# A change to a kernel

A Trainium2 kernel in raw Bass. Each change is traced through the code before it is run; then its result is given, and at the end why.

## The inputs

From the reference program:

~~~python
kernel_name = 'mk_audio_tower_d2_tok_audfeat768_r4_a84fa1'
~~~

The reference program's inputs, by name, type and shape:

~~~text
x: float32 [16, 256, 192]
L0_tok_w: float32 [192, 1]
L0_tok_b: float32 [1]
L0_attn_Wq: float32 [192, 192]
L0_attn_bq: float32 [192]
L0_attn_Wk: float32 [192, 192]
L0_attn_bk: float32 [192]
L0_attn_Wv: float32 [192, 192]
L0_attn_bv: float32 [192]
L0_attn_Wo: float32 [192, 192]
L0_attn_bo: float32 [192]
L0_attn_ws: float32 [16]
L0_attn_bs: float32 [1]
L0_ffn_W1: float32 [768, 192]
L0_ffn_b1: float32 [768]
L0_ffn_W2: float32 [192, 768]
L0_ffn_b2: float32 [192]
L0_ffn_s_gelu: float32 []
L0_ffn_s_out: float32 []
L1_attn_Wq: float32 [192, 192]
L1_attn_bq: float32 [192]
L1_attn_Wk: float32 [192, 192]
L1_attn_bk: float32 [192]
L1_attn_Wv: float32 [192, 192]
L1_attn_bv: float32 [192]
L1_attn_Wo: float32 [192, 192]
L1_attn_bo: float32 [192]
L1_ffn_W1: float32 [16, 192, 192]
L1_ffn_b1: float32 [16, 192]
L1_ffn_W2: float32 [16, 192, 192]
L1_ffn_b2: float32 [16, 192]
L1_ffn_Wg: float32 [16, 192]
L1_ffn_bg: float32 [16]
~~~

## The kernel

This version passes the check below. Parts that the changes do not touch are left out, as marked.

~~~python
from contextlib import ExitStack
import concourse.bass as bass
from concourse import mybir
F32 = mybir.dt.float32
BF16 = mybir.dt.bfloat16
I32 = mybir.dt.int32
U32 = mybir.dt.uint32
U8 = mybir.dt.uint8
ALU = mybir.AluOpType
ACT = mybir.ActivationFunctionType
AX = mybir.AxisListType
RMAX = bass.bass_isa.ReduceOp.max
B, N, D = 16, 256, 192
KEEP = int(round(N * 0.7))
TA = 128
TB = KEEP - TA
TILES = ((0, TA), (1, TB))
HEADS, HD = 12, 16
DA, DB = 128, D - 128
SLOTS = B + 2
ROWS = 2 * SLOTS
UA = KEEP
UB = (KEEP + 1) // 2
UNITS = UA + UB
UG = 16
GROUPS = -(-UNITS // UG)
BODY = 2 * GROUPS
DVE_UNITS = 10
CHUNK = 4
CHUNKS = -(-GROUPS // CHUNK)
PT_COLS = GROUPS * 128
VC = HD + 1
EPS = 1e-5
HID = 4 * D
HT = HID // 128
HW = HT * KEEP
C2 = 1.4426950408889634
ROUNDS = HEADS // 4
PAIRS = HEADS // 2
EXPERTS = 16
XT = (B * KEEP + EXPERTS * 127) // 128
MAGIC = 1.5 * 2.0 ** 23
def build(nc, I, out):
    ctx = ExitStack()
    with ctx:
        def sb(name, shape, dt=F32):
            return ctx.enter_context(nc.sbuf_tensor(name, shape, dt))
        def ps(name):
            return ctx.enter_context(nc.psum_tensor(name, [128, 512], F32))
        def sem(name):
            return ctx.enter_context(nc.semaphore(name))
        resid = sb("resid", [128, SLOTS, 2, D])
# ... lines 53 to 63 left out
        def carve(shape):
            size = 1
            for n in shape[1:]:
                size *= n
            a = shared[0:shape[0], carved[0]:carved[0] + size]
            carved[0] += size
            if len(shape) == 2:
                return a
            names = "abc"[:len(shape) - 1]
            dims = {c: n for c, n in zip(names[1:], shape[2:])}
            return a.rearrange(f"p ({' '.join(names)}) -> p {' '.join(names)}", **dims)
# ... lines 75 to 130 left out
        psum = ctx.enter_context(nc.psum_tensor("psum", [128, 8 * 512], F32))
        bank_k0, bank_k1, bank_s0, bank_s1, bank_pta, bank_ptb, bank_pre, bank_out = (
            psum[:, 512 * n:512 * n + 512] for n in range(8))
# ... lines 134 to 139 left out
        ctx1 = work[:, 2 * B * D + 16 * KEEP:2 * B * D + 19 * KEEP]
# ... lines 141 to 147 left out
        KE = 2 * B * EXPERTS
# ... lines 149 to 176 left out
        xs_dram = nc.dram_tensor("xs_dram", (XT * 128, D), F32, kind="Internal").ap()
        ys_dram = nc.dram_tensor("ys_dram", (XT * 128, D), F32, kind="Internal").ap()
# ... lines 179 to 194 left out
        xqT = [[sb(f"xqT{n}a", [DA, KEEP], BF16), sb(f"xqT{n}b", [DB, KEEP], BF16)] for n in range(2)]
# ... lines 196 to 203 left out
        scores_dram = nc.dram_tensor("scores_dram", (2 * B, 128), F32, kind="Internal").ap()
# ... lines 205 to 276 left out
        xqT_psum = sem("xqT_psum")
        xqT_ready = sem("xqT_ready")
        qkv_psum = sem("qkv_psum")
        qkv_out = sem("qkv_out")
# ... lines 281 to 287 left out
        pair_pt = sem("pair_pt")
        ctx1_psum = sem("ctx1_psum")
        ctx1_out = sem("ctx1_out")
# ... lines 291 to 293 left out
        proj1_psum = sem("proj1_psum")
        added1 = sem("added1")
# ... lines 296 to 321 left out
        def units(g):
            return min(UG, UNITS - g * UG)
        def parts(g, lo, hi):
            hi = min(hi, units(g))
            cut = min(max(UA - g * UG, lo), hi)
            return [(h, a, e) for h, a, e in ((0, lo, cut), (1, cut, hi)) if e > a]
        def sums(eng, dst, k, q, g, lo, hi):
            for h, a, e in parts(g, lo, hi):
                ins = eng.tensor_tensor(
                    dst[:, a * KEEP:e * KEEP].rearrange("p (u s) -> p u s", s=KEEP),
                    k[:, h * KEEP:(h + 1) * KEEP].unsqueeze(1).to_broadcast([128, e - a, KEEP]),
                    q[:, g * UG + a:g * UG + e].unsqueeze(2).to_broadcast([128, e - a, KEEP]), ALU.add)
            return ins
        def staged(eng, step, lags, count=B):
            ahead, behind = lags
            first = max(4, behind + behind % 2)
            last = count - ahead - (count - ahead) % 2
            for i in range(first):
                step(i, i % 2)
            with eng.Fori(first // 2, last // 2) as j:
                for par in range(2):
                    step(2 * j + par, par)
            for i in range(last, count + behind):
                step(i, i % 2)
        def real(b, count=B):
            return not isinstance(b, int) or 0 <= b < count
        def need(eng, sem, value):
            if not isinstance(value, int) or value > 0:
                eng.wait_ge(sem, value)
        @block.sync
        def _(sp):
# ... lines 353 to 386 left out
            sp.dma_start(wg[1][DB:DB + 1, :], I["L1_ffn_bg"].rearrange("(o d) -> o d", o=1)).then_inc(e_loaded, 16)
            sp.wait_ge(added1, 2 * B)
            for dst, wt, bias in ((ew1, "L1_ffn_W1T", "L1_ffn_b1"), (ew2, "L1_ffn_W2T", "L1_ffn_b2")):
                for r, (lo, hi) in enumerate(((0, DA), (DA, D))):
# ... lines 391 to 394 left out
            def expert_step(i, par):
                if real(i, XT):
                    need(sp, exT_psum, i - 1)
                    sp.dma_start(xs[par][:, :], xs_dram[bass.ds(128 * i, 128), :]).then_inc(xs_loaded[par], 16)
                if real(i - 4, XT):
                    sp.wait_ge(ey_ready, i - 3)
                    sp.dma_start(ys_dram[bass.ds(128 * (i - 4), 128), :], ey[par][:, :]).then_inc(ys_stored[par], 16)
            staged(sp, expert_step, (0, 4), XT)
            for b in range(B):
                sp.wait_ge(summed, b + 1)
                for t, rows in TILES:
                    sp.dma_start(out[b, t * TA:t * TA + rows, :], resid[0:rows, b + 1, t, :]).then_inc(stored, 16)
            sp.wait_ge(stored, 16 * 2 * B)
        @block.gpsimd
        def _(pool):
            step = [0]
            def chain(ins):
                step[0] += 1
                ins.then_inc(const_step, 1)
                pool.wait_ge(const_step, step[0])
# ... lines 415 to 445 left out
            def pool_sums(b, par, g):
                n = b * GROUPS + g
                if g == 0:
                    pool.wait_ge(q_ready, b + 1)
                    pool.wait_ge(k_ready, b + 1)
                pool.wait_ge(tanh_done, n + 1)
                sums(pool, args[(par * GROUPS + g) % 2], k_sb[par], q_cols[par], g, DVE_UNITS, UG).then_inc(args_pool, 1)
# ... lines 453 to 460 left out
            def chain1(ins):
                at[0] += 1
                ins.then_inc(w1_step, 1)
                pool.wait_ge(w1_step, at[0])
# ... lines 465 to 485 left out
            for t, rows in TILES:
                r = resid[0:rows, 1:B + 1, t, :]
                pool.tensor_tensor(r, r, bo1[0:rows, :].unsqueeze(1).to_broadcast([rows, B, D]), ALU.add).then_inc(bo_added, 1)
            pool.wait_ge(added1, 2 * B)
            pool.memset(lower[:, :], 1.0)
            pool.memset(ones[:, :], 1.0)
# ... lines 492 to 523 left out
        def _(act):
# ... lines 525 to 556 left out
            def exps(n, slot):
                act.wait_ge(smax_done, n + 1)
                act.wait_ge(turned, n + 1)
                act.activation(p_sb[slot][:, :], s_sb[slot][:, :], ACT.Exp, bias=s_min[slot][:, :],
                               scale=-1.0).then_inc(exp_done, 1)
# ... lines 562 to 577 left out
            def ffn_step(i, par):
                if real(i + 1):
# ... lines 580 to 582 left out
                    x = fx[1 - par]
                    act.activation(x[0][:, :], bank_pre[:, 0:KEEP], ACT.Copy)
                    act.activation(x[1][:, :], bank_pre[0:DB, KEEP:2 * KEEP], ACT.Copy).then_inc(f_xT_ready, 1)
                if real(i):
                    if not isinstance(i, int) or i >= 2:
# ... lines 588 to 595 left out
            ffn_step(-1, 1)
            staged(act, ffn_step, (1, 0))
            act.wait_ge(var_ready, 3)
            act.activation(std[:, :], var[:, :], ACT.Sqrt).then_inc(std_ready, 1)
            act.preload_act_table_set("exp_and_others")
            def attn1_step(b, par):
                for u in range(PAIRS):
                    n, slot = PAIRS * b + u, u % 2
                    m = n - 2
                    if real(m, PAIRS * B):
                        uu, pp = ((u - 2), par) if u >= 2 else (u - 2 + PAIRS, 1 - par)
                        act.wait_ge(pair_turned, m + 1)
                        cols = slice(2 * uu * KEEP, 2 * uu * KEEP + 2 * KEEP)
                        act.activation(pt1[pp][0][:, cols], bank_pt[0][:, 0:2 * KEEP], ACT.Copy)
                        act.activation(pt1[pp][1][0:TB, cols], bank_pt[1][0:TB, 0:2 * KEEP], ACT.Copy).then_inc(pair_pt, 1)
                    if real(n, PAIRS * B):
                        act.wait_ge(pair_neg, n + 1)
                        need(act, pair_clipped, n - 1)
                        for e in range(2):
                            for t in range(2):
                                c = 2 * e + t
                                ins = act.activation(y1[slot][:, c * KEEP:(c + 1) * KEEP], pair_banks[slot][:, e, t, :],
                                                     ACT.Identity, bias=pneg[slot][:, c:c + 1], scale=C2 * 2.0 ** 23)
                        ins.then_inc(pair_scaled, 1)
                    if u == 3 and real(b + 1):
                        k_out(b + 1, 1 - par)
            def k_out(c, par):
                act.wait_ge(qkv_psum, 4 * c + 2)
                for r in range(2):
                    ins = act.activation(k1[par][:, r, :], bank_pre[:, r * KEEP:(r + 1) * KEEP],
                                         ACT.Identity, bias=bqk1[1][:, r:r + 1], scale=x_scale[:, :])
                ins.then_inc(qkv_out, 1)
            act.wait_ge(x3_step, 2)
            k_out(0, 0)
            staged(act, attn1_step, (1, 1))
            act.wait_ge(var_ready, 4)
            act.activation(std[:, :], var[:, :], ACT.Sqrt).then_inc(std_ready, 1)
            act.preload_act_table(ACT.Gelu)
            act.wait_ge(e_consts, 4)
            def gate_step(i, par):
                act.wait_ge(gxT_psum, i + 1)
                need(act, gate_psum, i - 1)
                act.activation(gxT[par][0][:, :], bank_k[par][:, 0:KEEP], ACT.Copy)
                act.activation(gxT[par][1][0:DB, :], bank_k[par][0:DB, KEEP:2 * KEEP], ACT.Copy).then_inc(gxT_ready, 1)
            staged(act, gate_step, (0, 0))
            def expert_step(i, par):
                if real(i - 1, XT):
                    act.wait_ge(eh_psum, i)
                    need(act, ehT_psum, i - 2)
                    act.activation(eh[1 - par][:, :], bank_s[1 - par][:, 0:D], ACT.Gelu).then_inc(eh_ready, 1)
                if real(i - 3, XT):
                    act.wait_ge(ey_psum, i - 2)
                    if real(i - 5, XT):
                        act.wait_ge(ys_stored[1 - par], 8 * (i - 6 + par) + 16)
                    act.activation(ey[1 - par][:, :], out_banks[1 - par][:, 0:D], ACT.Copy).then_inc(ey_ready, 1)
            staged(act, expert_step, (0, 5), XT)
        @block.vector
        def _(dve):
            for part in (resid[:, 0, :, :], resid[:, SLOTS - 1, :, :], stats[:, :, :], mean[:, :], rstd[:, :],
                         q_cols[0][:, :], q_cols[1][:, :], v_sb[0][:, :, :, :], v_sb[1][:, :, :, :],
                         xT[1][DB:DB + 1, :], ctxT[1][DB:DB + 1, :],
# ... lines 657 to 662 left out
            for k in range(2 * B):
                ins = dve.tensor_tensor_reduce(x_prod[:, k, :], x_all[:, k, :], tok_w[:, :], 1.0, 0.0,
                                               ALU.mult, ALU.add, tok_score[:, k:k + 1])
            ins.then_inc(dots_done, 1)
            dve.wait_ge(dots_done, 1)
            dve.tensor_scalar(tok_score[:, :], tok_score[:, :], tok_b[:, :], None, ALU.add).then_inc(scores_ready, 1)
            dve.wait_ge(consts, 1)
            dve.tensor_scalar(ws_place[:, :, :], ws_place[:, :, :], ws_col[:, :], -1.0, ALU.mult, ALU.mult).then_inc(ws_ready, 1)
            dve.tensor_scalar(bs_neg[:, :], bs_neg[:, :], -1.0, None, ALU.mult).then_inc(ws_ready, 1)
            dve.wait_ge(ws_ready, 2)
            dve.wait_ge(scoresT_psum, 1)
            dve.tensor_copy(tok_rowsT[:, :], bank_out[0:2 * B, 0:128]).then_inc(scoresT_ready, 1)
            dve.wait_ge(rows_loaded, 16 * 4)
            with dve.Fori(0, B) as b:
                for t in range(2):
# ... lines 678 to 685 left out
                    dve.wait_ge(compared, 4 * b + 2 * t + 2)
            dve.tensor_tensor(rank[:, :], above[:, :], ties[:, :], ALU.add).then_inc(rank_ready, 1)
            dve.wait_ge(rank_ready, 1)
            with dve.Fori(0, B // 2) as i:
                for par in range(2):
# ... lines 691 to 695 left out
                    ins.then_inc(onehot_ready, 1)
            def tile_stats(slot):
                for t, rows in TILES:
                    ins = dve.bn_stats(stats[0:rows, 2 * slot + t, :], resid[0:rows, slot, t, :])
                return ins
            with dve.Fori(0, B) as b:
                dve.wait_ge(resid_ready, b + 3)
                tile_stats(b + 1).then_inc(stats_done, 1)
            steps = [0]
            def link(ins):
                steps[0] += 1
                ins.then_inc(ln_step, 1)
                dve.wait_ge(ln_step, steps[0])
            def finish_stats(n):
                mE, mO, vE, vO = (stats[:, :, c] for c in (1, 4, 2, 5))
                dve.tensor_tensor(mean[:, :], mE, mO, ALU.add)
                dve.tensor_tensor(diff[:, :], mE, mO, ALU.subtract)
                link(dve.tensor_tensor(var[:, :], vE, vO, ALU.add))
                dve.tensor_scalar(mean[:, :], mean[:, :], 0.5, None, ALU.mult)
                dve.tensor_scalar(var[:, :], var[:, :], 1.0 / D, EPS, ALU.mult, ALU.add)
                link(dve.scalar_tensor_tensor(diff[:, :], diff[:, :], 0.25, diff[:, :], ALU.mult, ALU.mult))
                dve.tensor_tensor(var[:, :], var[:, :], diff[:, :], ALU.add).then_inc(var_ready, 1)
                dve.wait_ge(std_ready, n)
                link(dve.reciprocal(rstd[:, :], std[:, :]))
                link(dve.tensor_tensor(newt[:, :], rstd[:, :], rstd[:, :], ALU.mult))
                link(dve.tensor_tensor(newt[:, :], newt[:, :], var[:, :], ALU.mult))
                link(dve.tensor_scalar(newt[:, :], newt[:, :], -0.5, 1.5, ALU.mult, ALU.add))
                link(dve.tensor_tensor(rstd[:, :], rstd[:, :], newt[:, :], ALU.mult))
            dve.wait_ge(stats_done, B)
            finish_stats(1)
            def normalise(slot):
                for t, rows in TILES:
                    k = 2 * slot + t
                    ins = dve.tensor_scalar(normed[0:rows, t, :], resid[0:rows, slot, t, :],
                                            mean[0:rows, bass.ds(k, 1)], rstd[0:rows, bass.ds(k, 1)],
                                            ALU.subtract, ALU.mult)
                return ins
            def pre_norm(c):
                normalise(c + 1).then_inc(normed_ready, 1)
            def pre_xT(c):
                dve.wait_ge(xT_psum, c + 1)
                dve.tensor_copy(xT[0][:, :], bank_pre[:, 0:KEEP])
                dve.tensor_copy(xT[1][0:DB, :], bank_pre[0:DB, KEEP:2 * KEEP]).then_inc(xT_ready, 1)
            def pre_qk(c, par):
                dve.wait_ge(q_psum, c + 1)
                q = q_cols[par]
                dve.tensor_copy(q[:, 0:UA], bank_pre[:, 0:KEEP])
                dve.tensor_copy(q[0:64, UA:UNITS], bank_pre[0:64, KEEP:2 * KEEP:2])
                dve.tensor_copy(q[64:128, UA:UNITS - 1], bank_pre[64:128, KEEP + 1:2 * KEEP:2]).then_inc(q_ready, 1)
                dve.wait_ge(k_psum, c + 1)
                dve.tensor_copy(k_sb[par][:, :], bank_k[par][:, 0:2 * KEEP]).then_inc(k_ready, 1)
            def pre_v(c, par):
                dve.wait_ge(v_psum, c + 1)
                for t, rows in TILES:
                    ins = dve.tensor_copy(v_sb[par][0:rows, t, :, 0:HD],
                                          bank_pre[0:rows, t * D:(t + 1) * D].rearrange("p (h d) -> p h d", d=HD))
                ins.then_inc(v_ready, 1)
            def turn_out(b, par, c):
                last = min(CHUNK * c + CHUNK, GROUPS) - 1
                cols = (last + 1 - CHUNK * c) * 128
                dve.wait_ge(turned, b * GROUPS + last + 5)
                dve.tensor_copy(pt[par][0][:, CHUNK * c * 128:CHUNK * c * 128 + cols], bank_pt[0][:, 0:cols])
                dve.tensor_copy(pt[par][1][0:TB, CHUNK * c * 128:CHUNK * c * 128 + cols],
                                bank_pt[1][0:TB, 0:cols]).then_inc(pt_ready, 1)
            def ctx_out(b):
                dve.wait_ge(ctx_psum, b + 1)
                for t, rows in TILES:
                    c = bank_out[0:rows, t * HEADS * VC:(t + 1) * HEADS * VC].rearrange("p (h v) -> p h v", v=VC)
                    ins = dve.reciprocal(inv_sum[0:rows, t, :], c[:, :, HD])
                ins.then_inc(ctx_inv, 1)
                dve.wait_ge(ctx_inv, b + 1)
                for t, rows in TILES:
                    c = bank_out[0:rows, t * HEADS * VC:(t + 1) * HEADS * VC].rearrange("p (h v) -> p h v", v=VC)
                    ins = dve.tensor_tensor(ctx_sb[0:rows, t, :].rearrange("p (h d) -> p h d", d=HD), c[:, :, 0:HD],
                                            inv_sum[0:rows, t, :].unsqueeze(2).to_broadcast([rows, HEADS, HD]), ALU.mult)
                ins.then_inc(ctx_ready, 1)
            def ctxT_out(b):
                dve.wait_ge(ctxT_psum, b + 1)
                dve.tensor_copy(ctxT[0][:, :], bank_out[:, 0:KEEP])
                dve.tensor_copy(ctxT[1][0:DB, :], bank_out[0:DB, KEEP:2 * KEEP]).then_inc(ctxT_ready, 1)
            def add_out(b):
                dve.wait_ge(proj_psum, b + 1)
                for t, rows in TILES:
                    ins = dve.tensor_tensor(resid[0:rows, b, t, :], resid[0:rows, b, t, :],
                                            bank_out[0:rows, t * D:(t + 1) * D], ALU.add)
                ins.then_inc(resid_added, 1)
                dve.wait_ge(resid_added, 2 * b + 1)
                tile_stats(b).then_inc(resid_added, 1)
            def dve_sums(b, par, g):
                n = b * GROUPS + g
                if g == 0:
                    dve.wait_ge(q_ready, b + 1)
                dve.wait_ge(tanh_done, n + 1)
                sums(dve, args[(par * GROUPS + g) % 2], bank_k[par], q_cols[par], g, 0, DVE_UNITS).then_inc(args_dve, 1)
            def smax(b, par, g):
                n = b * GROUPS + g
                slot = (par * GROUPS + g) % 2
                dve.wait_ge(scored, n + 1)
                dve.wait_ge(exp_done, n + 1)
                dve.tensor_scalar(s_sb[slot][:, :], bank_s[slot][:, 0:KEEP], bs_neg[:, :], None, ALU.add, ALU.min,
                                  accum_out=s_min[slot][:, :]).then_inc(smax_done, 1)
# ... lines 797 to 821 left out
            def wchain(ins):
                wlink[0] += 1
                ins.then_inc(w_step, 1)
                dve.wait_ge(w_step, wlink[0])
# ... lines 826 to 863 left out
            def ffn_norm(i, par):
                for t, rows in TILES:
                    k = 2 * (i + 1) + t
                    ins = dve.tensor_scalar(fnorm[par][0:rows, t, :], resid[0:rows, i + 1, t, :],
                                            mean[0:rows, bass.ds(k, 1)], rstd[0:rows, bass.ds(k, 1)],
                                            ALU.subtract, ALU.mult)
                ins.then_inc(f_normed, 1)
            def ffn_step(i, par):
# ... lines 872 to 874 left out
                if real(i - 2):
# ... lines 876 to 895 left out
                    dve.wait_ge(f_added, 2 * b + 1)
                    tile_stats(b + 1).then_inc(f_added, 1)
                if real(i - 1):
                    b = i - 1
# ... lines 900 to 902 left out
                    dve.wait_ge(quant_step, 2 * b + 1)
                    dve.tensor_scalar(g, g, 127.0, MAGIC, ALU.min, ALU.add).then_inc(quant_step, 1)
                    dve.wait_ge(quant_step, 2 * b + 2)
                    if not isinstance(b, int) or b >= 2:
# ... lines 907 to 915 left out
            with dve.Fori(0, B) as b:
                for t, rows in TILES:
                    k = 2 * (b + 1) + t
                    ins = dve.tensor_scalar(xn3[0:rows, bass.ds(k - 2, 1), :].rearrange("p o d -> p (o d)"),
                                            resid[0:rows, b + 1, t, :],
                                            mean[0:rows, bass.ds(k, 1)], rstd[0:rows, bass.ds(k, 1)],
                                            ALU.subtract, ALU.mult)
# ... lines 923 to 938 left out
                ins = dve.tensor_scalar(part, part, x_inv[0:rows, :], -128.0, ALU.mult, ALU.max)
            ins.then_inc(x3_step, 1)
            dve.wait_ge(x3_step, 3)
            for t, rows in TILES:
                part = xn3[0:rows, t::2, :]
                ins = dve.tensor_scalar(part, part, 127.0, MAGIC, ALU.min, ALU.add)
            ins.then_inc(x3_step, 1)
            dve.wait_ge(x3_step, 4)
            def xq_make(c, par):
                need(dve, xqT_psum, c - 1)
                for t, rows in TILES:
                    ins = dve.tensor_scalar(xq[par][0:rows, t, :],
                                            xn3[0:rows, bass.ds(2 * c + t, 1), :].rearrange("p o d -> p (o d)"),
                                            MAGIC, None, ALU.subtract)
                ins.then_inc(xq_ready, 1)
            def xqT_out(c, par):
                dve.wait_ge(xqT_psum, c + 1)
                b16 = bank_pre.bitcast(BF16)
                dve.tensor_copy(xqT[par][0][:, :], b16[:, 0:KEEP])
                dve.tensor_copy(xqT[par][1][:, :], b16[0:DB, 256:256 + KEEP]).then_inc(xqT_ready, 1)
            def q_out(c, par, fill):
                dve.wait_ge(qkv_psum, 4 * c + fill + 1)
                for col in range(2):
                    src = bank_pre[:, col * KEEP:(col + 1) * KEEP]
                    kind, r = (0, col) if fill == 0 else (col, 2)
                    dst = (q1 if kind == 0 else k1)[par][:, r, 0:KEEP]
                    ins = dve.tensor_scalar(dst, src, x_scale[:, :], bqk1[kind][:, r:r + 1], ALU.mult, ALU.add)
                ins.then_inc(qkv_out, 1)
            def v_out(c, par):
                dve.wait_ge(qkv_psum, 4 * c + 4)
                for t, rows in TILES:
                    ins = dve.scalar_tensor_tensor(
                        v1[par][0:rows, t, :, 0:HD],
                        bank_pre[0:rows, t * D:(t + 1) * D].rearrange("p (h d) -> p h d", d=HD), x_scale[0:rows, :],
                        bv1[0:rows, :].rearrange("p (h d) -> p h d", d=HD), ALU.mult, ALU.add)
                ins.then_inc(qkv_out, 1)
            def ctx1_part(b, lo, hi, k):
                dve.wait_ge(ctx1_psum, 2 * b + k + 1)
                dve.tensor_copy(ctx1[:, lo * KEEP:hi * KEEP], bank_out[:, 0:(hi - lo) * KEEP]).then_inc(ctx1_out, 1)
            def ctx1_divide(b, lo, hi, k):
                dve.wait_ge(sums_psum, 2 * b + k + 1)
                dve.reciprocal(inv1[:, lo * KEEP:hi * KEEP], bank_out[:, 0:(hi - lo) * KEEP]).then_inc(sums_inv, 1)
                dve.wait_ge(sums_inv, 2 * b + k + 1)
                dve.tensor_tensor(ctxn[:, lo * KEEP:hi * KEEP], ctx1[:, lo * KEEP:hi * KEEP],
                                  inv1[:, lo * KEEP:hi * KEEP], ALU.mult).then_inc(ctxn_ready, 1)
            def attn1_step(b, par):
                for u in range(PAIRS):
                    n, slot = PAIRS * b + u, u % 2
                    if real(n, PAIRS * B):
                        dve.wait_ge(pair_scored, n + 1)
                        need(dve, pair_scaled, n - 1)
                        dve.tensor_reduce(pmax[slot][:, :, :], pair_banks[slot], AX.X, ALU.max).then_inc(pair_maxed, 1)
                        dve.wait_ge(pair_maxed, n + 1)
                        dve.tensor_scalar(pneg[slot][:, :], pmax[slot][:, :, :].rearrange("p e t -> p (e t)"),
                                          -C2 * 2.0 ** 23, None, ALU.mult).then_inc(pair_neg, 1)
                    if real(n - 1, PAIRS * B):
                        other = p1[1 - slot].bitcast(I32)
                        dve.wait_ge(pair_scaled, n)
                        need(dve, pair_turned, n - 2)
                        dve.tensor_scalar(other, y1[1 - slot], -1.0, -126.0 * 2.0 ** 23, ALU.min, ALU.max).then_inc(pair_clipped, 1)
                        dve.wait_ge(pair_clipped, n)
                        dve.tensor_scalar(other, other, -(1 << 30), None, ALU.bitwise_xor).then_inc(pair_powered, 1)
                    if u == 0 and real(b - 1):
                        ctx1_part(b - 1, 0, 2, 0)
                    if u == 1 and real(b - 1):
                        ctx1_divide(b - 1, 0, 2, 0)
                    if u == 2 and real(b - 1):
                        ctx1_part(b - 1, 2, 3, 1)
                    if u == 3 and real(b - 1):
                        ctx1_divide(b - 1, 2, 3, 1)
                    if u == 4 and real(b - 1):
                        dve.wait_ge(proj1_psum, b)
                        for t, rows in TILES:
                            r = resid[0:rows, b, t, :]
                            ins = dve.tensor_tensor(r, r, bank_out[0:rows, t * D:(t + 1) * D], ALU.add)
                        ins.then_inc(added1, 1)
                        dve.wait_ge(added1, 2 * b - 1)
                        tile_stats(b).then_inc(added1, 1)
                    if not real(b + 1):
                        continue
                    if u == 0:
                        xq_make(b + 1, 1 - par)
                    if u == 1:
                        xqT_out(b + 1, 1 - par)
                    if u in (2, 4):
                        q_out(b + 1, 1 - par, u - 2)
                    if u == 5:
                        v_out(b + 1, 1 - par)
            xq_make(0, 0)
            xqT_out(0, 0)
            q_out(0, 0, 0)
            q_out(0, 0, 2)
            v_out(0, 0)
            dve.wait_ge(bo_added, 2)
            staged(dve, attn1_step, (1, 1))
            dve.wait_ge(added1, 2 * B)
            finish_stats(4)
            dve.wait_ge(e_consts, 4)
            logits, hot, work_a, work_b = gate
            dve.memset(logits, 0.0).then_inc(g_step, 1)
            dve.wait_ge(g_step, 1)
            def gate_step(i, par):
                if real(i):
                    for t, rows in TILES:
                        k = 2 * (i + 1) + t
                        ins = dve.tensor_scalar(xn4[0:rows, bass.ds(k - 2, 1), :].rearrange("p o d -> p (o d)"),
                                                resid[0:rows, i + 1, t, :],
                                                mean[0:rows, bass.ds(k, 1)], rstd[0:rows, bass.ds(k, 1)],
                                                ALU.subtract, ALU.mult)
                    ins.then_inc(n4_ready, 1)
                    dve.wait_ge(n4_ready, 2 * i + 1)
                    need(dve, gxT_psum, i - 1)
                    for t, rows in TILES:
                        ins = dve.tensor_copy(fnorm[par][0:rows, t, :],
                                              xn4[0:rows, bass.ds(2 * i + t, 1), :].rearrange("p o d -> p (o d)"))
                    ins.then_inc(n4_ready, 1)
                if real(i - 2):
# ... lines 1056 to 1059 left out
                    ins.then_inc(gate_out, 1)
            staged(dve, gate_step, (0, 2))
            gsteps = [1]
            def glink(ins):
                gsteps[0] += 1
                ins.then_inc(g_step, 1)
                dve.wait_ge(g_step, gsteps[0])
# ... lines 1067 to 1100 left out
            def expert_step(i, par):
                if real(i, XT):
                    dve.wait_ge(exT_psum, i + 1)
                    need(dve, eh_psum, i - 1)
                    dve.tensor_copy(exT[par][0][:, :], bank_k[par][:, 0:128])
                    dve.tensor_copy(exT[par][1][0:DB, :], bank_k[par][0:DB, 128:256]).then_inc(exT_ready, 1)
                if real(i - 2, XT):
                    dve.wait_ge(ehT_psum, i - 1)
                    need(dve, ey_psum, i - 3)
                    dve.tensor_copy(ehT[par][0][:, :], bank_pt[par][:, 0:128])
                    dve.tensor_copy(ehT[par][1][0:DB, :], bank_pt[par][0:DB, 128:256]).then_inc(ehT_ready, 1)
# ... lines 1112 to 1119 left out
        def _(pe):
            pe.wait_ge(scores_ready, 1)
            pe.wait_ge(consts, 1)
            pe.transpose(bank_out[0:2 * B, 0:128], tok_score[:, :], ident[:, :]).then_inc(scoresT_psum, 1)
            pe.sem_inc(picked, 2)
            with pe.Fori(0, B // 2) as i:
# ... lines 1126 to 1140 left out
            def turn_tokens(bank, src):
                for r, (lo, hi) in enumerate(((0, DA), (DA, D))):
                    for t, rows in TILES:
                        ins = pe.transpose(bank[0:hi - lo, r * KEEP + t * TA:r * KEEP + t * TA + rows],
                                           src[0:rows, t, lo:hi], ident[0:rows, 0:rows])
                return ins
            def product(out, lhs, rhs):
                pe.matmul(out, lhs[0], rhs[0], start=True, stop=False)
                return pe.matmul(out, lhs[1], rhs[1], start=False, stop=True)
            def pre_turn(c):
                pe.wait_ge(normed_ready, c + 1)
                if not isinstance(c, int):
                    pe.wait_ge(v_ready, c)
                turn_tokens(bank_pre, normed).then_inc(xT_psum, 1)
            def pre_qk_mm(c, par):
                pe.wait_ge(xT_ready, c + 1)
                x = (xT[0][:, :], xT[1][:, :])
                for h in range(2):
                    ins = product(bank_pre[:, h * KEEP:(h + 1) * KEEP], [w[:, 128 * h:128 * h + 128] for w in wq0], x)
                ins.then_inc(q_psum, 1)
                for h in range(2):
                    ins = product(bank_k[par][:, h * KEEP:(h + 1) * KEEP], [w[:, 128 * h:128 * h + 128] for w in wk0], x)
                ins.then_inc(k_psum, 1)
            def pre_v_mm(c):
                pe.wait_ge(q_ready, c + 1)
                for t, rows in TILES:
                    ins = product(bank_pre[0:rows, t * D:(t + 1) * D],
                                  [x[:, t * TA:t * TA + rows] for x in xT], [w[:, :] for w in wv0])
                ins.then_inc(v_psum, 1)
# ... lines 1170 to 1182 left out
            def turn_group(b, par, g):
                n = b * GROUPS + g
                pslot = (par * GROUPS + g - 3) % 2
                bb, gg = (b, g - 3) if g >= 3 else (b - 1, g - 3 + GROUPS)
                c, k = gg // CHUNK, gg % CHUNK
                pe.wait_ge(exp_done, n + 2)
                if k == 0:
                    pe.wait_ge(pt_ready, CHUNKS * bb + c + 2)
                pe.transpose(bank_pt[0][:, 128 * k:128 * k + 128], p_sb[pslot][:, 0:TA], ident[:, :])
                pe.transpose(bank_pt[1][0:TB, 128 * k:128 * k + 128], p_sb[pslot][:, TA:KEEP],
                             ident[:, :]).then_inc(turned, 1)
            def head_cols(h, t0, rows):
                first, step = (h, 8) if h < 8 else (8 * UA + h - 8, 4)
                return slice(first + step * t0, first + step * (t0 + rows - 1) + 1, step)
            def context(b, par, heads):
                for h in heads:
                    for t, rows in TILES:
                        o = bank_out[0:rows, t * HEADS * VC + h * VC:t * HEADS * VC + (h + 1) * VC]
                        for s, srows in TILES:
                            ins = pe.matmul(o, pt[1 - par][s][0:srows, head_cols(h, t * TA, rows)],
                                            v_sb[1 - par][0:srows, s, h, :], start=(s == 0), stop=(s == 1))
                return ins
            def lagging(b, par, g, last=False):
# ... lines 1206 to 1213 left out
                if g == 11:
                    pe.wait_ge(ctx_ready, b + 1)
                    turn_tokens(bank_out, ctx_sb).then_inc(ctxT_psum, 1)
                if g == 13:
                    pe.wait_ge(ctxT_ready, b + 1)
# ... lines 1219 to 1241 left out
            def ffn_step(i, par):
                if real(i + 1):
                    pe.wait_ge(f_normed, i + 2)
                    if not isinstance(i, int) or i >= 0:
                        pe.wait_ge(f_xT_ready, i + 1)
                    turn_tokens(bank_pre, fnorm[1 - par]).then_inc(f_xT_psum, 1)
                if real(i):
                    pe.wait_ge(f_xT_ready, i + 1)
# ... lines 1250 to 1269 left out
            def xq_turn(c, par):
                pe.wait_ge(xq_ready, c + 1)
                need(pe, qkv_out, 4 * c)
                b16 = bank_pre.bitcast(BF16)
                for r, (lo, hi) in enumerate(((0, DA), (DA, D))):
                    for t, rows in TILES:
                        ins = pe.transpose(b16[0:hi - lo, r * 256 + t * TA:r * 256 + t * TA + rows],
                                           xq[par][0:rows, t, lo:hi], ident16[0:rows, 0:rows])
                ins.then_inc(xqT_psum, 1)
            def split_product(pairs):
                out, terms = pairs
                for n, (lhs, rhs) in enumerate(terms):
                    ins = pe.matmul(out, lhs, rhs, start=(n == 0), stop=(n == len(terms) - 1))
                return ins
            def qkv_mm(c, par, fill):
                if fill == 0:
                    pe.wait_ge(xqT_ready, c + 1)
                else:
                    pe.wait_ge(qkv_out, 4 * c + fill)
                x = xqT[par]
                if fill < 3:
# ... lines 1291 to 1300 left out
                ins.then_inc(qkv_psum, 1)
            def context1(b, par, r, col):
                for s, srows in TILES:
                    for j in range(4):
                        h = 4 * r + j
                        ins = pe.matmul(bank_out[32 * j:32 * j + 32, col * KEEP:(col + 1) * KEEP],
                                        v1[par][0:srows, s, h, :], pt1[par][s][0:srows, h * KEEP:(h + 1) * KEEP],
                                        start=(s == 0), stop=(s == 1))
                return ins
            def spread_sums(b, lo, hi, k):
                pe.wait_ge(ctx1_out, 2 * b + k + 1)
                pe.matmul(bank_out[:, 0:(hi - lo) * KEEP], pick_sum[:, :], ctx1[:, lo * KEEP:hi * KEEP],
                          start=True, stop=True).then_inc(sums_psum, 1)
            def attn1_step(b, par):
                for u in range(PAIRS):
                    n, slot = PAIRS * b + u, u % 2
                    if real(n, PAIRS * B):
                        if u == 0:
                            pe.wait_ge(qkv_out, 4 * b + 3)
                        need(pe, pair_scaled, n - 1)
                        for t in range(2):
                            for e in range(2):
                                r, j = (2 * u + e) // 4, (2 * u + e) % 4
                                ins = pe.matmul(pair_banks[slot][:, e, t, :],
                                                q1[par][32 * j:32 * j + 32, r, t * TA:(t + 1) * TA],
                                                k1[par][32 * j:32 * j + 32, r, :], start=True, stop=True)
                        ins.then_inc(pair_scored, 1)
                    m = n - 2
                    if real(m, PAIRS * B):
                        pe.wait_ge(pair_powered, m + 1)
                        need(pe, pair_pt, m)
                        p = p1[slot].rearrange("p (e t s) -> p e t s", e=2, t=2)
                        for e in range(2):
                            for s, srows in TILES:
                                for t, rows in TILES:
                                    c = e * KEEP + t * TA
                                    ins = pe.transpose(bank_pt[s][0:srows, c:c + rows],
                                                       p[0:rows, e, t, s * TA:s * TA + srows], ident[0:rows, 0:rows])
                        ins.then_inc(pair_turned, 1)
                    if real(b - 1):
                        if u == 0:
                            pe.wait_ge(pair_pt, PAIRS * (b - 1) + 4)
                            context1(b - 1, 1 - par, 1, 1).then_inc(ctx1_psum, 1)
                        if u == 1:
                            spread_sums(b - 1, 0, 2, 0)
                        if u == 2:
                            pe.wait_ge(pair_pt, PAIRS * b)
                            pe.wait_ge(ctxn_ready, 2 * b - 1)
                            context1(b - 1, 1 - par, 2, 0).then_inc(ctx1_psum, 1)
                        if u == 3:
                            spread_sums(b - 1, 2, 3, 1)
                        if u == 4:
                            pe.wait_ge(ctxn_ready, 2 * b)
                            for t, rows in TILES:
                                for r in range(ROUNDS):
                                    ins = pe.matmul(bank_out[0:rows, t * D:(t + 1) * D],
                                                    ctxn[:, r * KEEP + t * TA:r * KEEP + t * TA + rows], wo1[:, r, :],
                                                    start=(r == 0), stop=(r == ROUNDS - 1))
                            ins.then_inc(proj1_psum, 1)
                    if u == 5 and real(b):
                        need(pe, added1, 2 * b)
                        pe.wait_ge(qkv_out, 4 * b + 4)
                        pe.wait_ge(pair_pt, PAIRS * b + 2)
                        context1(b, par, 0, 0)
                    if real(b + 1):
                        if u == 1:
                            xq_turn(b + 1, 1 - par)
                        if u >= 2:
                            qkv_mm(b + 1, 1 - par, u - 2)
            pe.wait_ge(w1_ready, 1)
            pe.wait_ge(w1_loaded, 16 * 20)
            xq_turn(0, 0)
            for fill in range(4):
                qkv_mm(0, 0, fill)
            staged(pe, attn1_step, (1, 1))
            pe.wait_ge(e_loaded, 16 * 9)
            def gate_step(i, par):
                if real(i):
                    pe.wait_ge(n4_ready, 2 * i + 2)
                    need(pe, gxT_ready, i - 1)
                    turn_tokens(bank_k[par], fnorm[par]).then_inc(gxT_psum, 1)
                if real(i - 1):
                    pe.wait_ge(gxT_ready, i)
                    need(pe, gate_out, i - 2)
                    for t, rows in TILES:
                        ins = product(bank_s[1 - par][0:rows, t * EXPERTS:(t + 1) * EXPERTS],
                                      [x[:, t * TA:t * TA + rows] for x in gxT[1 - par]], [w[:, :] for w in wg])
                    ins.then_inc(gate_psum, 1)
            staged(pe, gate_step, (0, 1))
            pe.wait_ge(chosen, 1)
            hot = gate[1].rearrange("p e k -> p (e k)")
            pe.matmul(bank_pt[0][:, 0:KE], lower[:, :], hot, start=True, stop=True)
            pe.matmul(bank_pt[1][:, 0:KE], ones[:, :], hot, start=True, stop=True).then_inc(prefix_psum, 1)
            def turn_tile(bank, src):
                pe.transpose(bank[:, 0:128], src[:, 0:DA], ident[:, :])
                return pe.transpose(bank[0:DB, 128:256], src[:, DA:D], ident[:, :])
            def expert_product(o, lhs, w, tile):
                e = pe.value_load(owner_i[0:1, bass.ds(tile, 1)], min_val=0, max_val=EXPERTS - 1)
                pe.matmul(o, lhs[0][:, :], w[0][:, bass.ds(e * D, D)], start=True, stop=False)
                return pe.matmul(o, lhs[1][:, :], w[1][:, bass.ds(e * D, D)], start=False, stop=True)
# ... lines 1401 to 1419 left out
_TURNED = ["L0_attn_Wq", "L0_attn_Wk", "L0_attn_Wv", "L0_attn_Wo", "L0_ffn_W1", "L0_ffn_W2",
           "L1_ffn_W1", "L1_ffn_W2", "L1_ffn_Wg"]
_COLS = {"L0_ffn_b1": 128, "L1_attn_bq": 4 * HD, "L1_attn_bk": 4 * HD}
_INS = ["x", "L0_tok_w", "L0_tok_b", "L0_attn_bq", "L0_attn_bk", "L0_attn_bv", "L0_attn_bo", "L0_attn_ws", "L0_attn_bs",
# ... lines 1424 to 1426 left out
def kernel(**inputs):
# ... lines 1428 to 1433 left out
    for name in _INS + _TURNED + list(_COLS):
# ... lines 1435 to 1443 left out
        aps[name] = nc.dram_tensor(f"in_{name}", a.shape, _mybir.dt.from_np(a.dtype), kind="ExternalInput").ap()
    out = nc.dram_tensor("out", (B, KEEP, D), F32, kind="ExternalOutput").ap()
# ... lines 1446 to 1449 left out
~~~

## The check

Each version is built for the chip and then run in the instruction-level simulator with its race detector on. The run must end, and the outputs must be finite and agree with the reference within bounds. A version can fail by a data race, a semaphore race, a deadlock, NaN or inf, wrong values, a read of memory that it has not written, or a refusal by the build. The simulator fills memory that was never written with NaN and refuses most reads of bytes that still belong to an earlier tile.

## Change 1, to the kernel above

~~~diff
--- before.py
+++ after.py
@@ -617,8 +617,22 @@
                                 ins = act.activation(y1[slot][:, c * KEEP:(c + 1) * KEEP], pair_banks[slot][:, e, t, :],
                                                      ACT.Identity, bias=pneg[slot][:, c:c + 1], scale=C2 * 2.0 ** 23)
                         ins.then_inc(pair_scaled, 1)
+                    if u == 0 and real(b - 1):
+                        ctx1_part(b - 1, 0, 2, 0)
+                    if u == 3 and real(b - 1):
+                        ctx1_part(b - 1, 2, 3, 1)
+                    if u == 1 and real(b + 1):
+                        xqT_out(b + 1, 1 - par)
                     if u == 3 and real(b + 1):
                         k_out(b + 1, 1 - par)
+            def ctx1_part(b, lo, hi, k):
+                act.wait_ge(ctx1_psum, 2 * b + k + 1)
+                act.activation(ctx1[:, lo * KEEP:hi * KEEP], bank_out[:, 0:(hi - lo) * KEEP], ACT.Copy).then_inc(ctx1_out, 1)
+            def xqT_out(c, par):
+                act.wait_ge(xqT_psum, c + 1)
+                b16 = bank_pre.bitcast(BF16)
+                act.activation(xqT[par][0][:, :], b16[:, 0:KEEP], ACT.Copy)
+                act.activation(xqT[par][1][:, :], b16[0:DB, 256:256 + KEEP], ACT.Copy).then_inc(xqT_ready, 1)
             def k_out(c, par):
                 act.wait_ge(qkv_psum, 4 * c + 2)
                 for r in range(2):
@@ -626,6 +640,7 @@
                                          ACT.Identity, bias=bqk1[1][:, r:r + 1], scale=x_scale[:, :])
                 ins.then_inc(qkv_out, 1)
             act.wait_ge(x3_step, 2)
+            xqT_out(0, 0)
             k_out(0, 0)
             staged(act, attn1_step, (1, 1))
             act.wait_ge(var_ready, 4)
@@ -951,11 +966,6 @@
                                             xn3[0:rows, bass.ds(2 * c + t, 1), :].rearrange("p o d -> p (o d)"),
                                             MAGIC, None, ALU.subtract)
                 ins.then_inc(xq_ready, 1)
-            def xqT_out(c, par):
-                dve.wait_ge(xqT_psum, c + 1)
-                b16 = bank_pre.bitcast(BF16)
-                dve.tensor_copy(xqT[par][0][:, :], b16[:, 0:KEEP])
-                dve.tensor_copy(xqT[par][1][:, :], b16[0:DB, 256:256 + KEEP]).then_inc(xqT_ready, 1)
             def q_out(c, par, fill):
                 dve.wait_ge(qkv_psum, 4 * c + fill + 1)
                 for col in range(2):
@@ -972,9 +982,6 @@
                         bank_pre[0:rows, t * D:(t + 1) * D].rearrange("p (h d) -> p h d", d=HD), x_scale[0:rows, :],
                         bv1[0:rows, :].rearrange("p (h d) -> p h d", d=HD), ALU.mult, ALU.add)
                 ins.then_inc(qkv_out, 1)
-            def ctx1_part(b, lo, hi, k):
-                dve.wait_ge(ctx1_psum, 2 * b + k + 1)
-                dve.tensor_copy(ctx1[:, lo * KEEP:hi * KEEP], bank_out[:, 0:(hi - lo) * KEEP]).then_inc(ctx1_out, 1)
             def ctx1_divide(b, lo, hi, k):
                 dve.wait_ge(sums_psum, 2 * b + k + 1)
                 dve.reciprocal(inv1[:, lo * KEEP:hi * KEEP], bank_out[:, 0:(hi - lo) * KEEP]).then_inc(sums_inv, 1)
@@ -984,6 +991,12 @@
             def attn1_step(b, par):
                 for u in range(PAIRS):
                     n, slot = PAIRS * b + u, u % 2
+                    if u == 0 and real(b - 2):
+                        dve.wait_ge(proj1_psum, b - 1)
+                        for t, rows in TILES:
+                            r = resid[0:rows, b - 1, t, :]
+                            ins = dve.tensor_tensor(r, r, bank_out[0:rows, t * D:(t + 1) * D], ALU.add)
+                        ins.then_inc(added1, 1)
                     if real(n, PAIRS * B):
                         dve.wait_ge(pair_scored, n + 1)
                         need(dve, pair_scaled, n - 1)
@@ -998,39 +1011,27 @@
                         dve.tensor_scalar(other, y1[1 - slot], -1.0, -126.0 * 2.0 ** 23, ALU.min, ALU.max).then_inc(pair_clipped, 1)
                         dve.wait_ge(pair_clipped, n)
                         dve.tensor_scalar(other, other, -(1 << 30), None, ALU.bitwise_xor).then_inc(pair_powered, 1)
-                    if u == 0 and real(b - 1):
-                        ctx1_part(b - 1, 0, 2, 0)
                     if u == 1 and real(b - 1):
                         ctx1_divide(b - 1, 0, 2, 0)
-                    if u == 2 and real(b - 1):
-                        ctx1_part(b - 1, 2, 3, 1)
-                    if u == 3 and real(b - 1):
+                    if u == 4 and real(b - 1):
                         ctx1_divide(b - 1, 2, 3, 1)
-                    if u == 4 and real(b - 1):
-                        dve.wait_ge(proj1_psum, b)
-                        for t, rows in TILES:
-                            r = resid[0:rows, b, t, :]
-                            ins = dve.tensor_tensor(r, r, bank_out[0:rows, t * D:(t + 1) * D], ALU.add)
-                        ins.then_inc(added1, 1)
-                        dve.wait_ge(added1, 2 * b - 1)
-                        tile_stats(b).then_inc(added1, 1)
+                    if u == 1 and real(b - 2):
+                        dve.wait_ge(added1, 2 * b - 3)
+                        tile_stats(b - 1).then_inc(added1, 1)
                     if not real(b + 1):
                         continue
                     if u == 0:
                         xq_make(b + 1, 1 - par)
-                    if u == 1:
-                        xqT_out(b + 1, 1 - par)
                     if u in (2, 4):
                         q_out(b + 1, 1 - par, u - 2)
                     if u == 5:
                         v_out(b + 1, 1 - par)
             xq_make(0, 0)
-            xqT_out(0, 0)
             q_out(0, 0, 0)
             q_out(0, 0, 2)
             v_out(0, 0)
             dve.wait_ge(bo_added, 2)
-            staged(dve, attn1_step, (1, 1))
+            staged(dve, attn1_step, (1, 2))
             dve.wait_ge(added1, 2 * B)
             finish_stats(4)
             dve.wait_ge(e_consts, 4)
@@ -1339,17 +1340,20 @@
                         ins.then_inc(pair_turned, 1)
                     if real(b - 1):
                         if u == 0:
+                            need(pe, added1, 2 * b - 3)
                             pe.wait_ge(pair_pt, PAIRS * (b - 1) + 4)
+                            pe.wait_ge(qkv_out, 4 * b)
+                            context1(b - 1, 1 - par, 0, 0)
                             context1(b - 1, 1 - par, 1, 1).then_inc(ctx1_psum, 1)
                         if u == 1:
                             spread_sums(b - 1, 0, 2, 0)
-                        if u == 2:
+                        if u == 3:
                             pe.wait_ge(pair_pt, PAIRS * b)
                             pe.wait_ge(ctxn_ready, 2 * b - 1)
                             context1(b - 1, 1 - par, 2, 0).then_inc(ctx1_psum, 1)
-                        if u == 3:
+                        if u == 4:
                             spread_sums(b - 1, 2, 3, 1)
-                        if u == 4:
+                        if u == 5:
                             pe.wait_ge(ctxn_ready, 2 * b)
                             for t, rows in TILES:
                                 for r in range(ROUNDS):
@@ -1357,11 +1361,6 @@
                                                     ctxn[:, r * KEEP + t * TA:r * KEEP + t * TA + rows], wo1[:, r, :],
                                                     start=(r == 0), stop=(r == ROUNDS - 1))
                             ins.then_inc(proj1_psum, 1)
-                    if u == 5 and real(b):
-                        need(pe, added1, 2 * b)
-                        pe.wait_ge(qkv_out, 4 * b + 4)
-                        pe.wait_ge(pair_pt, PAIRS * b + 2)
-                        context1(b, par, 0, 0)
                     if real(b + 1):
                         if u == 1:
                             xq_turn(b + 1, 1 - par)
~~~

### Trace

1. Hunks in order.
 - ACT `attn1_step`: adds `ctx1_part` at u=0 and u=3 (reads `bank_out`, writes `ctx1`, increments `ctx1_out`) and `xqT_out` at u=1 (reads `bank_pre`, writes `xqT`, increments `xqT_ready`).
 - ACT prologue: `xqT_out(0, 0)` before `k_out(0, 0)`.
 - DVE: both helpers and their calls go.
 - DVE: the residual add moves to u=0 of step b for batch b-2, and its stats to u=1. The second `ctx1_divide` moves from u=3 to u=4. Lags become (1, 2).
 - PE: context rounds 0 and 1 both run at u=0 of step b. Round 2 moves to u=3, the second spread to u=4, the projection to u=5. The u=5 block for round 0 goes, with its waits on `added1`, `qkv_out` and `pair_pt`.

2. Legality of the ACT operands. `b16[:, 0:KEEP]` is a bf16 PSUM read; the Trainium skill's PSUM page lets ScalarE read any dtype at element alignment. The outputs `xqT` and `ctx1` are SBUF. `ctx1` spans 3*179 columns, and the ranges 0:358 and 358:537 match `bank_out` reads of 358 and 179 columns. Each is under 512. `ctx1_part` and `xqT_out` are defined before `staged(act, ...)` runs them. Copy of fp32 keeps the values, and the quantised integers of `xqT` fit bf16. Legal.

3. Does the first `xqT_out` on ACT hang? ACT waits for `x3_step` 2, then `xqT_psum` 1. DVE runs on to `x3_step` 4 and `xq_make(0,0)`, PE turns, ACT copies, and PE fill 0 waits `xqT_ready` 1. DVE fill 0 gives `qkv_out` 1, ACT's `k_out` gives 2, fill 2 gives 3 and `v_out` 4. No link points backwards.

4. `bank_pre` and `xqT` for c=b+1. PE turns after `qkv_out` reaches 4(b+1), so the last `v_out` read is done. ACT reads after `xqT_psum` b+2, and fill 0 overwrites after `xqT_ready` b+2. The old readers of `xqT[1-par]` are the matmuls of batch b-1, earlier on PE than the turn; the skill's TensorE page says matmuls complete in program order. DVE lost a wait on `xqT_psum`, but `xq_make` keeps its own `need(dve, xqT_psum, c - 1)`, which covers `xq[par]`'s reader of batch c-2.

5. Counts of `added1`. At DVE step b the add yields 2(b-2)+1 = 2b-3 and the stats yield 2b-2. b=2 gives 1 and 2; b=9 gives 15 and 16; b=17 gives 31 and 32. `staged` with (1, 2) has first=4 and last=14, then static steps 14 to 17, so b=17 exists and supplies 2*B=32 for SP, Pool and DVE. At b=17 all pair work, divides and next-batch work are off. The stats wait of 2b-3 follows its own add. Every increment is DVE's, so no wait is ambiguous. PE at b=1 has `need(..., -1)`, skipped.

6. `bank_out` through step b=5, batch 4.
 - PE u=0 waits `added1` 7, which is batch 3's add, the last reader of the projection. It writes rounds 0 and 1; `ctx1_psum` reaches 9.
 - ACT waits 2*4+0+1=9, copies, and `ctx1_out` becomes 9.
 - PE u=1 waits 9 and spreads. DVE u=1 waits `sums_psum` 9, inverts, multiplies; `ctxn_ready` becomes 9.
 - PE u=3 waits 2b-1=9, writes round 2; `ctx1_psum` 10. ACT u=3 copies; `ctx1_out` 10.
 - PE u=4 spreads; DVE u=4 divides; `ctxn_ready` 10.
 - PE u=5 waits 10 and projects; `proj1_psum` 5. DVE step 6 u=0 waits b-1=5.
 PE, ACT and DVE therefore hold the bank in turn, with no collision.

7. Accumulation bits. Rounds 0 and 1 share the bank in columns 0:179 and 179:358. Round 1's `start` clears bits of each quadrant, but round 0 has already issued both of its `s` terms. Only bits go, not data. The four `j` groups of a round lie in different quadrants. All 128 partitions are written before ACT reads.

8. `ctx1`, which changes writer, and `ctxn`. ACT overwrites `ctx1[:, 0:2*KEEP]` at step b after `ctx1_psum` 2b-1. PE reached that after its step b-1 waits on `ctxn_ready` 2b-3 and 2b-2, so DVE's multiplies and PE's spreads of batch b-2 are complete. DVE reads ACT's data after `sums_psum`, which follows PE's wait on `ctx1_out`. `ctxn` is rewritten at u=1 after DVE waited `proj1_psum` b-1 at u=0. For the first write, at b=1, the chain passes through DVE's pair work, which starts after `bo_added` 2. Ordered.

9. Inputs of the delayed rounds. Rounds 0 and 1 need pairs 0 to 3: `pair_pt` 6(b-1)+4 matches. `v1` of batch b-1 needs `qkv_out` 4b, waited. Is `v1[1-par]` overwritten too soon by `v_out(b + 1)`? That waits `qkv_psum` 4(b+1)+4, posted by PE at u=5, after round 2 at u=3. `pt1[1-par]` is next written by ACT at step b+1 u=2, after a `pair_turned` PE posts in that step. Both survive.

10. Cycle hunt over one step.
 - PE u=0 needs `added1` from the start of DVE u=0, which needs only PE's u=5 of step b-1.
 - ACT u=0 ends on PE u=0. PE u=1 needs ACT u=0 and `xq_make` from DVE u=0.
 - DVE u=1's divide needs PE u=1's spread; PE u=1's transposes need `pair_powered` 6b, made in DVE u=0.
 - ACT u=1 needs PE's turn at u=1. PE u=2 fill 0 needs ACT u=1.
 - PE u=3 needs DVE u=2, ACT u=2 and `ctxn_ready` from DVE u=1. ACT u=3 needs `pair_neg` of DVE u=3, then PE u=3's context and fill 1.
 - PE u=4 needs `ctx1_out` and `k_out`'s `qkv_out`, both ACT u=3. DVE u=4 needs PE u=4.
 - PE u=5 needs DVE u=4; `v_out` at DVE u=5 needs fill 3.
 No cycle appears.

11. Tail. At b=16 PE waits `pair_pt` 94, then 96; ACT supplies pairs 94 and 95 at u=0 and u=1. `qkv_out` 64 equals `v_out(15)`. `added1` 29 comes from DVE step 16. `proj1_psum` 16 feeds DVE step 17. Users of reused storage start at `added1` 32, after all of it. The body of `qkv_mm` is partly left out; its visible waits suffice here.

12. Weighing. No fault was found. The riskiest new access is PE's round 0 write into `bank_out` at u=0 while batch b-2's projection may still be unread; `need(pe, added1, 2 * b - 3)` closes it. The forecast is a pass.

Verdict before the run: it passes the check (chance of passing: 90 in 100).

### Result

The version passed the check.

## Why change 1 passed

A near version deadlocked:

~~~text
DeadlockException: Deadlock detected!
simulate(): machine quiescent with 20 timeline(s) still parked — deadlock:
  core 0 I-1420: parked on SemWait { wait: SyncWait { sync_type: semaphore, id: 184, ant_name: Some("ctx1_psum"), wait_mode: sem_ge_imm, wait_value: Some(3), wait_reg: None }, receive_overhead_ns: 8 }
  core 0 I-3420: parked on SemWait { wait: SyncWait { sync_type: semaphore, id: 176, ant_name: Some("pair_scored"), wait_mode: sem_ge_imm, wait_value: Some(14), wait_reg: None }, receive_overhead_ns: 11 }
[cut]
~~~

From that version to this one:

~~~diff
--- before.py
+++ after.py
@@ -1341,5 +1341,5 @@
                     if real(b - 1):
                         if u == 0:
-                            need(pe, added1, 2 * (b - 1))
+                            need(pe, added1, 2 * b - 3)
                             pe.wait_ge(pair_pt, PAIRS * (b - 1) + 4)
                             pe.wait_ge(qkv_out, 4 * b)
~~~

The easiest place to break is PE's wait on `added1`, the first in its `real(b - 1)` block at u=0 of step b. Rounds 0 and 1 of batch b-1 overwrite `bank_out`, and batch b-2's projection must have been read first. That read is DVE's `tensor_tensor` add at u=0 of step b, which brings `added1` to 2b-3. The line `need(pe, added1, 2 * b - 3)` asks for exactly that add. The stats that raise `added1` to 2b-2 do not touch `bank_out`.

The near version asked for `2 * (b - 1)`. At b=2 this is 2, but DVE's u=0 add gives only 1. The second increment comes from `tile_stats(b - 1)` at u=1, behind DVE's `dve.wait_ge(pair_scored, n + 1)` with n=13, so 14. PE posts that score at its own u=1 and is held at u=0. The message shows the `pair_scored` wait at 14. It also shows `ctx1_psum` at 3, which is ACT's `2 * b + k + 1` for batch 1, posted by the context PE never reached. The printed part of the message does not show PE's own wait, so its place in the cycle comes from the code.

The deciding rule is from the code: a wait on an in-order engine must not need an increment that its peer issues only after waiting for that engine's later work.

On a chip. No chip run of this version is shown, and a pass in the simulator leaves that open.

The trace in hindsight. The forecast was right. Step 6 together with step 10 decided it: PE's u=0 wait needs only the add at the start of DVE's u=0, whose own input is the projection from PE's u=5 of step b-1. Step 5 separated the add (2b-3) from the stats (2b-2), the distinction the near version lost. The result settles, for the simulator, step 11's doubt about the partly left-out `qkv_mm`, and the tail at steps 16 and 17, where `added1` ends at 32.

To carry over. When a consumer and its follow-up share one semaphore and both move to a later pipeline step, check which of the two increments the bank's next writer waits for. Then check that the peer can post it before it waits on that writer's later work.
